# A change to a kernel

A Trainium2 kernel in raw Bass. Each change is traced through the code before it is run; then its result is given, and at the end why.

## The inputs

From the reference program:

~~~python
kernel_name = 'mk_xattn_seq_d2_seqx_r4_8bc5f0'
~~~

The reference program's inputs, by name, type and shape:

~~~text
x: float32 [16, 112, 256]
ctx_768: float32 [16, 375, 192]
L0_xattn_ln1_g: float32 [4, 256]
L0_xattn_ln1_b: float32 [4, 256]
L0_xattn_w_qkv: float32 [4, 256, 3072]
L0_xattn_w_sa_o: float32 [4, 1024, 256]
L0_xattn_b_sa_o: float32 [4, 256]
L0_xattn_ln2_g: float32 [4, 256]
L0_xattn_ln2_b: float32 [4, 256]
L0_xattn_w_q: float32 [4, 256, 1024]
L0_xattn_w_kv: float32 [4, 192, 2048]
L0_xattn_w_ca_o: float32 [4, 1024, 256]
L0_xattn_b_ca_o: float32 [4, 256]
L0_xattn_ln3_g: float32 [4, 256]
L0_xattn_ln3_b: float32 [4, 256]
L0_xattn_w_ff1: float32 [4, 256, 1024]
L0_xattn_b_ff1: float32 [4, 1024]
L0_xattn_w_ff2: float32 [4, 1024, 256]
L0_xattn_b_ff2: float32 [4, 256]
L1_xattn_W_proj: float32 [192, 256]
L1_xattn_b_proj: float32 [256]
L1_xattn_g_state: float32 [256]
L1_xattn_beta_state: float32 [256]
L1_xattn_g_input: float32 [256]
L1_xattn_beta_input: float32 [256]
L1_xattn_g_out: float32 [256]
L1_xattn_beta_out: float32 [256]
L1_xattn_W_u: float32 [512, 256]
L1_xattn_b_u: float32 [256]
L1_xattn_W_r: float32 [512, 256]
L1_xattn_b_r: float32 [256]
L1_xattn_W_n: float32 [512, 256]
L1_xattn_b_n: float32 [256]
~~~

## The kernel

This version passes the check below. Parts that the changes do not touch are left out, as marked.

~~~python
import concourse.bass as bass
from concourse import mybir
from contextlib import ExitStack
INPUTS = ['x', 'ctx_768',
          'L0_xattn_ln1_g', 'L0_xattn_ln1_b', 'L0_xattn_w_qkv', 'L0_xattn_w_sa_o', 'L0_xattn_b_sa_o',
          'L0_xattn_ln2_g', 'L0_xattn_ln2_b', 'L0_xattn_w_q', 'L0_xattn_w_kv', 'L0_xattn_w_ca_o', 'L0_xattn_b_ca_o',
          'L0_xattn_ln3_g', 'L0_xattn_ln3_b', 'L0_xattn_w_ff1', 'L0_xattn_b_ff1', 'L0_xattn_w_ff2', 'L0_xattn_b_ff2',
          'L1_xattn_W_proj', 'L1_xattn_b_proj', 'L1_xattn_g_state', 'L1_xattn_beta_state',
          'L1_xattn_g_input', 'L1_xattn_beta_input', 'L1_xattn_g_out', 'L1_xattn_beta_out',
          'L1_xattn_W_u', 'L1_xattn_b_u', 'L1_xattn_W_r', 'L1_xattn_b_r', 'L1_xattn_W_n', 'L1_xattn_b_n']
def xattn_stack_kernel(nc, x, ctx_768, ln1_g, ln1_b, w_qkv, w_sa_o, b_sa_o, ln2_g, ln2_b, w_q, w_kv, w_ca_o, b_ca_o,
                       ln3_g, ln3_b, w_ff1, b_ff1, w_ff2, b_ff2, W_proj, b_proj, g_state, beta_state,
                       g_input, beta_input, g_out, beta_out, W_u, b_u, W_r, b_r, W_n, b_n, out):
    f32 = mybir.dt.float32
    f32r = mybir.dt.float32r
    ALU = mybir.AluOpType
    ACT = mybir.ActivationFunctionType
    AX = mybir.AxisListType
    ds = bass.ds
    B, T, D = x.shape
    S, C = ctx_768.shape[1:]
    L = w_qkv.shape[0]
    INNER = w_q.shape[2]
    DH = 64
    H = INNER // DH
    HP = H // 2
    SP = S + S % 2
    KT = 3
    KC = S // KT
    CL = C - 128
    PAIRS = B // 2
    T2 = 2 * T
    BLK = 1024
    SLOTS = 4
    ROUNDS = B // 4
    SCALE = DH ** -0.5
    SCALE_OUT = float(D) ** -0.5
    EPS = 1e-5
    PHASES = 3
    SA_J, CA_J, FF_J, L1_J = 18, 38, 4, 12
    ctx = ExitStack()
    with ctx:
        def sb(name, shape, dt=f32):
            return ctx.enter_context(nc.sbuf_tensor(name, shape, dt))
        def sem(name):
            return ctx.enter_context(nc.semaphore(name))
        X = sb("X", [T, B, D])
        WH = sb("WH", [128, 8 * BLK], f32r)
        WL = sb("WL", [128, 8 * BLK], f32r)
        stage = sb("stage", [128, SLOTS, BLK])
# ... lines 51 to 62 left out
        V = sb("V", [128, 2, KT * INNER])
# ... lines 64 to 67 left out
        CT = sb("CT", [128, 2, 3, SP], f32r)
        P = sb("P", [T, 2, 4 * T])
        PT = sb("PT", [128, 2, 4 * T])
# ... lines 71 to 76 left out
        O = sb("O", [128, 2, 8 * DH])
# ... lines 78 to 82 left out
        OB = sb("OB", [T, L * PHASES, D])
        hcols = sb("hcols", [128, 4])
        LNV = 2 * L + 2
        FF_V = 6 * LNV
# ... lines 87 to 106 left out
        GO = O[0:T, 0, :].rearrange("p (v d) -> p v d", v=2)
        BP = O[0:KC, 1, 0:D]
# ... lines 109 to 112 left out
        def bank(name):
            return ctx.enter_context(nc.psum_tensor(name, [128, 512], f32))
        PJ = [bank(f"proj{i}") for i in range(2)]
        SC = [bank(f"scores{i}") for i in range(2)]
        TR = [bank(f"probsT{i}") for i in range(2)]
        OA = [bank(f"attn{i}") for i in range(2)]
        ctx_banks = [(SC[0], TR[0]), (SC[1], TR[1]), (OA[0], PJ[0]), (OA[1], PJ[1])]
        ctxT = nc.dram_tensor("ctxT_scratch", (B, 128, 3 * SP), f32).ap()
        consts_set = sem("consts_set")
        params_in = sem("params_in")
        params_turned = sem("params_turned")
        stage_in = [sem(f"stage_in{i}") for i in range(SLOTS)]
        w_split = [sem(f"w_split{i}") for i in range(SLOTS)]
        w_high = sem("w_high")
        ctx_raw_in = [sem(f"ctx_raw_in{i}") for i in range(4)]
        ctx_turned = sem("ctx_turned")
# ... lines 129 to 139 left out
        def group(prefix, names, pairs=()):
            return {**{n: sem(f"{prefix}_{n}") for n in names},
                    **{n: [sem(f"{prefix}_{n}{i}") for i in range(2)] for n in pairs}}
        sa = group("sa", ["qk_ready", "v_ready", "s_ready", "nb_ready", "exp_done", "t_ready", "o_ready",
                          "ot_ready", "ot_high", "y_ready", "dve_step"], ["pj_done", "pt_done", "o_done", "y_done"])
        ca = group("ca", ["q_ready", "v_ready", "k_high", "s_ready", "nb_ready", "exp_done", "t_ready", "o_ready",
                          "ot_ready", "ot_high", "y_ready", "dve_step", "qz_done"],
                   ["pj_done", "pt_done", "o_done", "y_done", "k_ready"])
        ff = group("ff", ["f_ready", "g_split", "y_ready", "ln_done", "dve_step"], ["pj_done", "y_done"])
        l1 = group("l1", ["xs_done", "x_ready", "tok_ready", "s_ready", "nb_ready", "exp_done", "t_ready", "o_ready",
                          "norm", "var", "rstd", "in_ready", "in_high", "in_low", "g_ready",
# ... lines 151 to 153 left out
        PRIME = 1
        primed = [*w_split, *ctx_in, *l1["out_read"], *ctx_split, *ctx_stored, *ca["k_ready"], ca["y_ready"], ff["y_ready"], ff["f_ready"],
                  sa["y_ready"], sa["v_ready"], ca["q_ready"], ca["v_ready"], ca["qz_done"], *sa["pj_done"], *sa["pt_done"], *sa["o_done"],
                  sa["exp_done"], *ca["pj_done"], *ca["pt_done"], *ca["o_done"], ca["exp_done"], *sa["y_done"], *ca["y_done"], *ff["pj_done"], *ff["y_done"], *l1["pj_done"],
                  *l1["pt_done"], l1["y_stored"]]
        class Steps:
            def __init__(self, eng, s, base, per):
                self.eng, self.s, self.base, self.per, self.n = eng, s, base, per, 0
            def __call__(self, ins, before_aggr=False):
                self.n += 1
                ins.then_inc(self.s, 1)
                self.eng.wait_ge(self.s, self.base + self.n)
                if before_aggr:
                    nc.vector.tensor_copy(spare[:, :], mhalf[0:T, 0:1])
            def close(self):
                assert self.n == self.per, (self.n, self.per)
        def rows_of(w, k, c0, n):
            return lambda lay, h: w[ds(lay, 1), k * 128 + 64 * h:k * 128 + 64 * h + 64, c0:c0 + n].rearrange(
                "l p n -> (l p) n")
        def tiles_of(w, k0, n=4):
            return lambda lay, h: w[ds(lay, 1), k0 * 128:(k0 + n) * 128, :].rearrange(
                "l (k p) n -> p (l k) n", p=128)[64 * h:64 * h + 64]
        def last_rows_of(w, c0, n):
            return lambda lay, h: w[ds(lay, 1), 128:128 + CL, c0:c0 + n].rearrange("l p n -> (l p) n")
        SA_BLOCKS = [(2, rows_of(w_qkv, 0, INNER, BLK)), (4, rows_of(w_qkv, 0, 2 * INNER, BLK)),
                     (0, rows_of(w_qkv, 0, 0, BLK)), (1, rows_of(w_qkv, 1, 0, BLK)),
                     (3, rows_of(w_qkv, 1, INNER, BLK)), (5, rows_of(w_qkv, 1, 2 * INNER, BLK)),
                     (6, tiles_of(w_sa_o, 0)), (7, tiles_of(w_sa_o, 4))]
        CA_BLOCKS = [(0, rows_of(w_q, 0, 0, BLK)), (1, rows_of(w_q, 1, 0, BLK)),
                     (2, rows_of(w_kv, 0, 0, BLK)), (4, last_rows_of(w_kv, 0, BLK)),
                     (3, rows_of(w_kv, 0, INNER, BLK)), (5, last_rows_of(w_kv, INNER, BLK)),
                     (6, tiles_of(w_ca_o, 0)), (7, tiles_of(w_ca_o, 4))]
        FF_BLOCKS = [(0, rows_of(w_ff1, 0, 0, BLK)), (1, rows_of(w_ff1, 1, 0, BLK)),
                     (3, tiles_of(w_ff2, 0)), (5, tiles_of(w_ff2, 4))]
        flat = lambda w: w.rearrange("(k p) n -> p k n", p=128)
        L1_BLOCKS = [(7, D, lambda h: W_proj[64 * h:64 * h + 64, :]), (0, D, lambda h: W_proj[128:128 + CL, :]),
                     (4, BLK, lambda h: flat(W_r)[64 * h:64 * h + 64]), (2, BLK, lambda h: flat(W_u)[64 * h:64 * h + 64]),
                     (6, BLK, lambda h: flat(W_n)[64 * h:64 * h + 64])]
        PER_LAYER = len(SA_BLOCKS) + len(CA_BLOCKS) + len(FF_BLOCKS)
        SHARED = {"sa": (2, 3, 4, 5), "ca": (14, 15), "ff": (16, 17, 18, 19)}
        LAYER_BLOCKS = SA_BLOCKS + CA_BLOCKS + FF_BLOCKS
        def last_use(n, lay):
            blk = LAYER_BLOCKS[n][0]
            if n < 8:
                if blk in (2, 4):
                    return [(ca["k_ready"][1], lay * (PAIRS * HP))]
                if blk in (6, 7):
                    return [(ca["y_ready"], lay * (PAIRS * 2))]
                if blk in (0, 1):
                    return [(ff["f_ready"], lay * (PAIRS * 4))]
                return [(ff["y_ready"], lay * (PAIRS * 2))]
            if n < 16:
                return [(sa["y_ready"], (lay + 1) * (PAIRS * 2)) if blk in (6, 7) else
                        (sa["v_ready"], (lay + 1) * (PAIRS * 4))]
            return [(ca["q_ready"], (lay + 1) * (PAIRS * 4)) if blk in (0, 1) else
                    (ca["v_ready"], (lay + 1) * (PAIRS * 12))]
        def loads(n, lay):
            return 32 * (lay * (PER_LAYER // SLOTS) + n // SLOTS + 1)
        def split_until(n, lay):
            return PRIME + lay * (PER_LAYER // SLOTS) + n // SLOTS + 1
        def highs(n, lay):
            return 2 * (lay * PER_LAYER + n + 1)
        def wcol(blk, off, n):
            return slice(blk * BLK + off, blk * BLK + off + n)
        block = ctx.enter_context(nc.Block())
        @block.sync
        def _(sp):
            def load_block(n, cols_n, src, done_before):
                sp.wait_ge(w_split[n % SLOTS], done_before)
                for h in (1, 0):
                    dst = stage[64 * h:64 * h + 64, n % SLOTS, 0:cols_n]
                    a = src(h)
                    if len(a.shape) == 3:
                        dst = dst.rearrange("p (k n) -> p k n", k=a.shape[1])
                    sp.dma_start(dst, a).then_inc(stage_in[n % SLOTS], 16)
            for s in primed:
                sp.sem_inc(s, PRIME)
            sp.wait_ge(consts_set, 1)
            sp.dma_start(X[:, :, :], x.rearrange("b t d -> t b d")).then_inc(params_in, 16)
            for n, v in enumerate((ln1_g, ln1_b, ln2_g, ln2_b, ln3_g, ln3_b)):
# ... lines 234 to 243 left out
            for ph, b in enumerate((b_sa_o, b_ca_o, b_ff2)):
                sp.dma_start(OB[:, ph:(L - 1) * PHASES + ph + 1:PHASES, :], b.partition_broadcast(T)) \
                    .then_inc(params_in, 16)
            def load_ctx(pair, b):
                sp.dma_start(CT[:, b, :, :].rearrange("p a s -> p (a s)").bitcast(f32),
                             ctxT[ds(2 * pair + b, 1), :, :].rearrange("o p n -> p (o n)")).then_inc(ctx_in[b], 16)
            with sp.Fori(0, L) as lay:
                for n in range(PER_LAYER):
                    load_block(n, BLK, lambda h: LAYER_BLOCKS[n][1](lay, h), split_until(n - SLOTS, lay))
                with sp.Fori(0, PAIRS) as pair:
                    it = lay * PAIRS + pair
                    for b in range(4):
                        sp.wait_ge(ctx_stored[b], PRIME + 16 * ROUNDS)
                    for b in range(2):
                        sp.wait_ge(ca["k_ready"][b], PRIME + (it + 1) * HP)
                        load_ctx((pair + 1) % PAIRS, b)
            sp.wait_ge(ca["ot_ready"], L * PAIRS * 4)
            sp.dma_start(BP, b_proj.partition_broadcast(KC)).then_inc(l1["vectors_in"], 16)
            sp.dma_start(GO[:, 0, :], g_out.partition_broadcast(T)).then_inc(l1["vectors_in"], 16)
            sp.dma_start(GO[:, 1, :], beta_out.partition_broadcast(T)).then_inc(l1["vectors_in"], 16)
            for m, (blk, cn, src) in enumerate(L1_BLOCKS):
                load_block(m, cn, src, split_until(m - SLOTS, L))
            with sp.Fori(0, PAIRS) as pair:
                for b in range(2):
# ... lines 268 to 274 left out
            for b in range(2):
                sp.wait_ge(ctx_in[b], PRIME + 16 * (L + 1) * PAIRS)
        @block.gpsimd
        def _(pool):
            nc.gpsimd.memset(prow[:, :], 0.0).then_inc(consts_set, 1)
            nc.gpsimd.memset(mhalf[:, :], -0.5).then_inc(consts_set, 1)
            nc.gpsimd.memset(ident[:, :], 0.0).then_inc(consts_set, 1)
            pool.wait_ge(consts_set, 3)
            nc.gpsimd.affine_select(out=ident[:, :], in_=ident[:, :], compare_op=ALU.not_equal, fill=1.0,
                                    base=0, pattern=[[-1, 128]], channel_multiplier=1).then_inc(consts_set, 1)
            for c in ctx_slots:
                nc.gpsimd.memset(c[:, :, S:SP].bitcast(f32), 0.0).then_inc(consts_set, 1)
            nc.gpsimd.memset(zeros[:, :], 0.0).then_inc(consts_set, 1)
            nc.gpsimd.memset(qzh[:, :, :, :].bitcast(f32), 0.0).then_inc(consts_set, 1)
            nc.gpsimd.memset(qzl[:, :, :, :].bitcast(f32), 0.0).then_inc(consts_set, 1)
            nc.gpsimd.memset(kz[:, :, :, :], 0.0).then_inc(consts_set, 1)
            pool.wait_ge(consts_set, 12)
            def split_block(n, blk, cols_n, loaded, high, before):
                pool.wait_ge(stage_in[n % SLOTS], loaded)
                pool.wait_ge(w_split[(n - 1) % SLOTS], before)
                half = min(cols_n, BLK // 2)
                for c in range(0, cols_n, half):
                    nc.gpsimd.tensor_tensor(WH[:, wcol(blk, c, half)], stage[:, n % SLOTS, c:c + half],
                                            zeros[:, 0:half], ALU.add).then_inc(w_high, 1)
                pool.wait_ge(w_high, high)
                nc.gpsimd.tensor_tensor(WL[:, wcol(blk, 0, cols_n)], stage[:, n % SLOTS, 0:cols_n],
                                        WH[:, wcol(blk, 0, cols_n)].bitcast(f32), ALU.subtract) \
                    .then_inc(w_split[n % SLOTS], 1)
            def layer_blocks(blocks, lay, powers):
                pool.wait_ge(ln_rstd, powers)
                for n in blocks:
                    for s, v in last_use(n, lay):
                        pool.wait_ge(s, PRIME + v)
                    split_block(n, LAYER_BLOCKS[n][0], BLK, loads(n, lay), highs(n, lay),
                                split_until(n - 1, lay))
            def power(event, src, dst, ready, done, per=1):
                pool.wait_ge(ready, event)
                nc.gpsimd.tensor_tensor(dst, src, mhalf[0:T, 0:2], ALU.pow).then_inc(done, 1)
            power(1, vare[:, :], rstd[:, :], ln_var, ln_rstd)
            with pool.Fori(0, L) as lay:
                layer_blocks((0, 1, 6, 7), lay, lay * (PHASES * PAIRS) + 1)
                with pool.Fori(0, PAIRS) as pair:
                    pool.wait_ge(w_split[7 % SLOTS], split_until(7, lay))
                    pool.wait_ge(ln_rstd, lay * (PHASES * PAIRS) + pair + 1)
                    power(lay * (PHASES * PAIRS) + pair + 2, vare[:, :], rstd[:, :], ln_var, ln_rstd)
                layer_blocks(range(8, 14), lay, lay * (PHASES * PAIRS) + PAIRS + 1)
                with pool.Fori(0, PAIRS) as pair:
                    pool.wait_ge(w_split[13 % SLOTS], split_until(13, lay))
                    it = lay * PAIRS + pair
                    pool.wait_ge(ca["qz_done"], PRIME + it * (8 * HP))
                    pool.wait_ge(ln_rstd, lay * (PHASES * PAIRS) + PAIRS + pair + 1)
                    power(lay * (PHASES * PAIRS) + PAIRS + pair + 2, vare[:, :], rstd[:, :], ln_var, ln_rstd)
                    pool.wait_ge(ln_rstd, lay * (PHASES * PAIRS) + PAIRS + pair + 2)
                    for hp in range(2 * HP):
                        b, h2 = hp // HP, hp % HP
                        if hp == 0:
                            for i in range(2):
                                pool.wait_ge(ca["pj_done"][i], PRIME + it * (CA_J // 2) + 2)
                        if hp >= 2:
                            pool.wait_ge(ca["s_ready"], it * (2 * H) + 2 * hp - 2)
                        pool.wait_ge(ca["qz_done"], PRIME + it * (8 * HP) + 4 * hp)
                        for a in range(2):
                            src = qT[64 * a:64 * a + 64, h2, b * T:(b + 1) * T]
                            nc.gpsimd.tensor_tensor(qzh[64 * a:64 * a + 64, hp % 2, a, :], src,
                                                    zeros[64 * a:64 * a + 64, 0:T], ALU.add).then_inc(ca["qz_done"], 1)
                        pool.wait_ge(ca["qz_done"], PRIME + it * (8 * HP) + 4 * hp + 2)
                        for a in range(2):
                            src = qT[64 * a:64 * a + 64, h2, b * T:(b + 1) * T]
                            nc.gpsimd.tensor_tensor(qzl[64 * a:64 * a + 64, hp % 2, a, :], src,
                                                    qzh[64 * a:64 * a + 64, hp % 2, a, :].bitcast(f32),
                                                    ALU.subtract).then_inc(ca["qz_done"], 1)
                with pool.Fori(0, PAIRS) as pair:
                    pool.wait_ge(ca["qz_done"], PRIME + (lay + 1) * (PAIRS * 8 * HP))
                    pool.wait_ge(ln_rstd, lay * (PHASES * PAIRS) + 2 * PAIRS + pair + 1)
                    power(lay * (PHASES * PAIRS) + 2 * PAIRS + pair + 2, vare[:, :], rstd[:, :], ln_var, ln_rstd)
            high = L * PER_LAYER * 2
            for m, (blk, cn, src) in enumerate(L1_BLOCKS):
                if m == 0:
                    pool.wait_ge(ln_rstd, L * (PHASES * PAIRS) + 1)
                    pool.wait_ge(ca["y_ready"], PRIME + L * PAIRS * 2)
                if m == 1:
                    pool.wait_ge(ff["f_ready"], PRIME + L * PAIRS * 4)
                high += max(1, cn // (BLK // 2))
                split_block(m, blk, cn, loads(m, L), high, split_until(m - 1, L))
            with pool.Fori(0, PAIRS) as pair:
                pool.wait_ge(w_split[4 % SLOTS], split_until(4, L))
                pool.wait_ge(ln_rstd, L * (PHASES * PAIRS) + pair + 1)
                power(L * (PHASES * PAIRS) + pair + 2, vare[:, :], rstd[:, :], ln_var, ln_rstd)
                pool.wait_ge(ln_rstd, L * (PHASES * PAIRS) + pair + 2)
                power(pair * 2 + 1, vare[:, :], rstd[:, :], l1["var"], l1["rstd"])
                pool.wait_ge(l1["rstd"], pair * 2 + 1)
                power(pair * 2 + 2, vare[:, :], rstd[:, :], l1["var"], l1["rstd"])
        @block.tensor
        def _(pe):
            def three(o, sh, sl, mh, ml, start, stop):
                nc.tensor.matmul(o, sh, mh, start=start, stop=False)
                nc.tensor.matmul(o, sh, ml, start=False, stop=False)
                return nc.tensor.matmul(o, sl, mh, start=False, stop=stop)
            def turn(o, src, n):
                return nc.tensor.transpose(o, src, ident[0:n, 0:n])
            def ln_turn(banks, event, pj=None, j=0):
                for b in range(2):
                    if pj:
                        pj(j + b)
                    pe.wait_ge(ln_xn, event * 2 + b + 1)
                    turn(banks[b][:, 0:T], xn[:, b, 0:128], T)
                    turn(banks[b][:, T:T2], xn[:, b, 128:256], T).then_inc(ln_turned, 1)
            def wait_block(n, lay):
                pe.wait_ge(w_split[n % SLOTS], split_until(n, lay))
            pe.wait_ge(consts_set, 4)
            pe.wait_ge(params_in, 16 * PARAM_DMAS)
            turn(OA[0][:, 0:128], prow[:, :], 128).then_inc(params_turned, 1)
            ln_turn(PJ, 0)
            with pe.Fori(0, ROUNDS) as i:
                for u in range(4):
                    pe.wait_ge(ctx_raw_in[u], 16 * (i + 1))
                    pe.wait_ge(ctx_split[u], PRIME + i)
                    pe.wait_ge(first_affine, 2)
                    for t in range(KT):
                        turn(ctx_banks[u][0][:, t * KC:(t + 1) * KC], craw[u][:, t, 0:128], KC)
                    for t in range(KT):
                        last = turn(ctx_banks[u][1][0:CL, t * KC:(t + 1) * KC], craw[u][:, t, 128:C], KC)
                    last.then_inc(ctx_turned, 1)
            for u in range(4):
                pe.wait_ge(ctx_split[u], PRIME + ROUNDS)
            pe.wait_ge(consts_set, 12)
            with pe.Fori(0, L) as lay:
                git0 = lay * (PHASES * PAIRS)
                with pe.Fori(0, PAIRS) as pair:
                    wait_block(4, lay)
                    for i in range(2):
                        pe.wait_ge(ff["pj_done"][i], PRIME + lay * (PAIRS * FF_J // 2))
                        pe.wait_ge(ff["y_done"][i], PRIME + lay * PAIRS)
                        pe.wait_ge(ca["exp_done"], PRIME + lay * (PAIRS * 2 * H))
                        pe.wait_ge(ca["pt_done"][i], PRIME + lay * (PAIRS * H))
                        pe.wait_ge(ca["o_done"][i], PRIME + lay * (PAIRS * 2))
                    it = lay * PAIRS + pair
                    pb = it * (SA_J // 2)
                    def pj(j):
                        pe.wait_ge(sa["pj_done"][j % 2], PRIME + pb + j // 2)
                        return PJ[j % 2]
                    def pj_out(j):
                        pe.wait_ge(sa["pj_done"][j % 2], PRIME + pb + j // 2 + 1)
                    pe.wait_ge(ln_low, git0 + pair + 1)
                    for hp in range(HP):
                        o = pj(hp)
                        for a in range(2):
                            for k in range(2):
                                w = wcol(2 * a + k, hp * 128, 128)
                                last = three(o[:, a * T2:(a + 1) * T2], WH[:, w], WL[:, w], hTh[:, k, :], hTl[:, k, :],
                                             k == 0, k == 1)
                        last.then_inc(sa["qk_ready"], 1)
                    def scores(s):
                        b = s // 4
                        for c in range(2):
                            hp = 2 * (s % 4) + c
                            last = nc.tensor.matmul(SC[s % 2][0:T, c * T2:(c + 1) * T2], qT[:, hp, b * T:(b + 1) * T],
                                                    kz[:, hp, :, b * T:(b + 1) * T], start=True, stop=True)
                        last.then_inc(sa["s_ready"], 1)
# ... lines 434 to 439 left out
                    for b in range(2):
                        for n in range(2):
                            o = pj(8 + 2 * b + n)
                            for k in range(2):
                                w = wcol(4 + k, n * 512, 512)
                                tt = slice(b * T, (b + 1) * T)
                                last = three(o[0:T, :], hTh[:, k, tt], hTl[:, k, tt], WH[:, w], WL[:, w], k == 0, k == 1)
                            last.then_inc(sa["v_ready"], 1)
                    def turn_out(i, j):
                        o = pj(j)
                        pe.wait_ge(sa["o_done"][i % 2], PRIME + it * 2 + i // 2 + 1)
                        for c in range(4):
                            last = turn(o[:, c * T:(c + 1) * T], O[0:T, i % 2, c * 128:(c + 1) * 128], T)
                        last.then_inc(sa["ot_ready"], 1)
                    def project(b, cs):
                        for c in cs:
                            w = wcol(6, c * D, D)
                            last = three(SC[b][0:T, 0:D], OTh[:, 8 * b + c, :], OTl[:, 8 * b + c, :], WH[:, w], WL[:, w],
                                         c == 0, c == HP - 1)
                        return last
                    for s in range(2, 11):
# ... lines 461 to 497 left out
                    turn_out(3, 17)
                    project(0, range(4, HP)).then_inc(sa["y_ready"], 1)
                    pj_out(16)
                    project(1, range(0, 4))
                    pj_out(17)
                    project(1, range(4, HP)).then_inc(sa["y_ready"], 1)
                with pe.Fori(0, PAIRS) as pair:
                    for i in range(2):
# ... lines 506 to 513 left out
                    def pj(j):
                        pe.wait_ge(ca["pj_done"][j % 2], PRIME + pb + j // 2)
                        return PJ[j % 2]
                    def pj_out(j):
                        pe.wait_ge(ca["pj_done"][j % 2], PRIME + pb + j // 2 + 1)
# ... lines 519 to 527 left out
                    def values(b, n):
                        t, c = n // 2, n % 2
                        tt = slice(t * KC, (t + 1) * KC)
                        o = pj(CA_JOBS[("v", b, n)])
                        w, wl = wcol(3, c * 512, 512), wcol(5, c * 512, 512)
                        three(o[0:KC, :], CT[:, b, 0, tt], CT[:, b, 1, tt], WH[:, w], WL[:, w], True, False)
                        nc.tensor.matmul(o[0:KC, :], CT[:, b, 2, tt], WH[:, wl], start=False, stop=False)
                        nc.tensor.matmul(o[0:KC, :], CT[:, b, 2, tt], WL[:, wl], start=False, stop=True) \
                            .then_inc(ca["v_ready"], 1)
                    def keys(hp):
                        b, h2 = hp // HP, hp % HP
                        o = pj(CA_JOBS[("k", hp)])
                        w, wl = wcol(2, h2 * 128, 128), wcol(4, h2 * 128, 128)
                        three(o[:, 0:SP], WH[:, w], WL[:, w], CT[:, b, 0, :], CT[:, b, 1, :], True, False)
                        nc.tensor.matmul(o[:, 0:SP], WH[:, wl], CT[:, b, 2, :], start=False, stop=False)
                        nc.tensor.matmul(o[:, 0:SP], WL[:, wl], CT[:, b, 2, :], start=False, stop=True) \
                            .then_inc(ca["k_ready"][b], 1)
                    def turn_out(i):
                        o = pj(CA_JOBS[("ot", i)])
                        pe.wait_ge(ca["o_done"][i % 2], PRIME + it * 2 + i // 2 + 1)
                        for c in range(4):
                            last = turn(o[:, c * T:(c + 1) * T], O[0:T, i % 2, c * 128:(c + 1) * 128], T)
                        last.then_inc(ca["ot_ready"], 1)
# ... lines 551 to 563 left out
                    def scores(h):
                        hp, a = h // 2, h % 2
                        if h < 2:
                            pe.wait_ge(ca["exp_done"], PRIME + it * (2 * H))
                            pe.wait_ge(ca["y_done"][h], PRIME + it)
                        if a == 0:
                            pe.wait_ge(ca["qz_done"], PRIME + it * (8 * HP) + 4 * hp + 4)
                            pj_out(CA_JOBS[("k", hp)])
                        three(SC[h % 2][0:T, 0:SP], qzh[:, hp % 2, a, :], qzl[:, hp % 2, a, :], Kh[:, hp % 2, :],
                              Kl[:, hp % 2, :], True, True).then_inc(ca["s_ready"], 1)
                    def turn_probs(h):
                        pe.wait_ge(ca["exp_done"], PRIME + it * (2 * H) + h + 1)
                        pe.wait_ge(ca["pt_done"][h % 2], PRIME + it * H + h // 2)
                        for t in range(KT):
                            last = turn(TR[h % 2][0:KC, t * T:(t + 1) * T], P[:, h % 2, t * KC:(t + 1) * KC], T)
                        last.then_inc(ca["t_ready"], 1)
# ... lines 580 to 620 left out
                with pe.Fori(0, PAIRS) as pair:
# ... lines 622 to 627 left out
                    def pj(j):
                        pe.wait_ge(ff["pj_done"][j % 2], PRIME + pb + j // 2)
                        return PJ[j % 2]
                    pe.wait_ge(ln_low, git0 + 2 * PAIRS + pair + 1)
                    for q in range(4):
                        o = pj(q)
                        for a in range(2):
                            for k in range(2):
                                w = wcol(k, (2 * q + a) * 128, 128)
                                last = three(o[:, a * T2:(a + 1) * T2], WH[:, w], WL[:, w], hTh[:, k, :], hTl[:, k, :],
                                             k == 0, k == 1)
                        last.then_inc(ff["f_ready"], 1)
                    ln_turn([SC[0], SC[1]], git0 + 2 * PAIRS + pair + 1)
                    for i in range(2):
                        wait_block(18 + i, lay)
                        pe.wait_ge(ff["y_done"][i], PRIME + it)
                    for f0, f1 in ((0, 6), (6, 8)):
                        for b in range(2):
                            for f in range(f0, f1):
                                if b == 0 and f % 2 == 0:
                                    pe.wait_ge(ff["g_split"], it * 4 + f // 2 + 1)
                                w = wcol(3 + 2 * (f // 4), (f % 4) * D, D)
                                tt = slice(b * T, (b + 1) * T)
                                last = three(OA[b][0:T, 0:D], Gh[:, f, tt], Gl[:, f, tt], WH[:, w], WL[:, w],
                                             f == 0, f == 7)
                            if f1 == 8:
                                last.then_inc(ff["y_ready"], 1)
            for i in range(2):
                pe.wait_ge(ff["pj_done"][i], PRIME + L * (PAIRS * FF_J // 2))
                pe.wait_ge(ff["y_done"][i], PRIME + L * PAIRS)
                wait_block(i, L)
            with pe.Fori(0, PAIRS) as pair:
                pb = pair * (L1_J // 2)
                def pj(j):
                    pe.wait_ge(l1["pj_done"][j % 2], PRIME + pb + j // 2)
                    return PJ[j % 2]
                def pj_out(j):
                    pe.wait_ge(l1["pj_done"][j % 2], PRIME + pb + j // 2 + 1)
# ... lines 666 to 671 left out
                for b in range(2):
                    pe.wait_ge(ctx_in[b], PRIME + 16 * (pair + L * PAIRS))
                    for m in range(2):
# ... lines 675 to 678 left out
                        nc.tensor.matmul(o[:, 0:SP], WL[:, wl], CT[:, b, 2, :], start=False, stop=True) \
                            .then_inc(l1["tok_ready"], 1)
                pe.wait_ge(ln_low, L * (PHASES * PAIRS) + pair + 1)
                def tokens(b):
                    for n, ts in enumerate(((0, 1), (2,))):
                        o = pj(5 + 2 * b + n)
                        for c, t in enumerate(ts):
                            tt = slice(t * KC, (t + 1) * KC)
                            oc = o[0:KC, c * D:(c + 1) * D]
                            w, wl = wcol(7, 0, D), wcol(0, 0, D)
                            three(oc, CT[:, b, 0, tt], CT[:, b, 1, tt], WH[:, w], WL[:, w], True, False)
                            nc.tensor.matmul(oc, CT[:, b, 2, tt], WH[:, wl], start=False, stop=False)
                            last = nc.tensor.matmul(oc, CT[:, b, 2, tt], WL[:, wl], start=False, stop=True)
                        last.then_inc(l1["tok_ready"], 1)
# ... lines 693 to 717 left out
                o_u = pj(10)
                def gate_half(o, blk, m, h, l, rows):
                    for k in range(2):
                        w = wcol(blk, (rows + k) * D + m * 128, 128)
                        last = three(o[:, m * T2:(m + 1) * T2], WH[:, w], WL[:, w], h[:, k, :], l[:, k, :],
                                     rows == 0 and k == 0, rows == 2 and k == 1)
                    return last
# ... lines 725 to 754 left out
        def _(act):
            def copy(o, i):
                return nc.scalar.activation(o, i, ACT.Copy)
            def affine_done(pj_done, base, j):
                for n in (j, j + 1):
                    act.wait_ge(pj_done[n % 2], PRIME + base + n // 2 + 1)
            def batch(i, u):
                return i * (-4) + (B - 4 + u)
            def load_raw(i, u):
                act.dma_start(craw[u], ctx_768[ds(batch(i, u), 1), :, :].rearrange("o (t p) c -> p (o t) c", p=KC)) \
                    .then_inc(ctx_raw_in[u], 16)
            def ctx_round(i, more):
                for u in range(4):
                    act.wait_ge(ctx_turned, 4 * i + u + 1)
                    act.wait_ge(ctx_stored[u], PRIME + 16 * i)
                    copy(ctx_slots[u][:, 0, 0:S], ctx_banks[u][0][:, 0:S])
                    copy(ctx_slots[u][0:CL, 2, 0:S], ctx_banks[u][1][0:CL, 0:S]).then_inc(ctx_high, 1)
                    if more:
                        load_raw(i + 1, u)
                for u in range(4):
                    act.wait_ge(ctx_split[u], PRIME + i + 1)
                    act.dma_start(ctxT[ds(batch(i, u), 1), :, :].rearrange("o p n -> p (o n)"),
                                  ctx_slots[u].rearrange("p a s -> p (a s)").bitcast(f32)).then_inc(ctx_stored[u], 16)
# ... lines 778 to 785 left out
            def split_high(blocks, lay):
                for n in blocks:
                    for s, v in last_use(n, lay):
                        act.wait_ge(s, PRIME + v)
                    act.wait_ge(stage_in[n % SLOTS], loads(n, lay))
                    act.wait_ge(w_high, highs(n - 1, lay))
                    copy(WH[:, wcol(LAYER_BLOCKS[n][0], 0, BLK)], stage[:, n % SLOTS, :]).then_inc(w_high, 2)
            with act.Fori(0, L) as lay:
                nc.scalar.activation(warm[:, :], mhalf[:, 0:1], ACT.Exp)
                split_high(SHARED["sa"], lay)
                with act.Fori(0, PAIRS) as pair:
                    it = lay * PAIRS + pair
                    pb = it * (SA_J // 2)
                    for hp in range(HP):
                        act.wait_ge(sa["qk_ready"], it * 8 + hp + 1)
                        o = PJ[hp % 2]
                        nc.scalar.activation(qT[:, hp, :], o[:, 0:T2], ACT.Copy, scale=-SCALE)
                        copy(kz[0:64, hp, 0, :], o[0:64, T2:2 * T2])
                        copy(kz[64:128, hp, 1, :], o[64:128, T2:2 * T2]).then_inc(sa["pj_done"][hp % 2], 1)
                    def out_high(i, j):
                        act.wait_ge(sa["ot_ready"], it * 4 + i + 1)
                        for u in (2, 3):
                            act.wait_ge(ctx_stored[u], PRIME + 16 * ROUNDS)
                        copy(OTh[:, 4 * i:4 * i + 4, :].rearrange("p c t -> p (c t)"), PJ[j % 2][:, 0:4 * T]) \
                            .then_inc(sa["ot_high"], 1)
# ... lines 811 to 831 left out
                with act.Fori(0, PAIRS) as pair:
# ... lines 833 to 838 left out
                    for job in CA_ORDER:
                        if job[0] == "k":
                            hp = job[1]
                            b = hp // HP
                            act.wait_ge(ca["k_ready"][b], PRIME + it * HP + hp % HP + 1)
                            copy(Kh[:, hp % 2, :], PJ[CA_JOBS[job] % 2][:, 0:SP]).then_inc(ca["k_high"], 1)
                        elif job[0] == "ln":
# ... lines 846 to 862 left out
                nc.scalar.activation(warm[:, :], mhalf[:, 0:1], ACT.Gelu)
                split_high(SHARED["ff"], lay)
                with act.Fori(0, PAIRS) as pair:
                    it = lay * PAIRS + pair
                    for q in range(4):
                        act.wait_ge(ff["f_ready"], PRIME + it * 4 + q + 1)
                        for a in range(2):
                            f = 2 * q + a
                            last = nc.scalar.activation(Gf[:, f, :], PJ[q % 2][:, a * T2:(a + 1) * T2], ACT.Gelu,
                                                        bias=pcol[:, ds(FF_V + lay * 8 + f, 1)])
                        last.then_inc(ff["pj_done"][q % 2], 1)
                    act.wait_ge(ff["ln_done"], 2 * (it + 1))
                    copy(hTh[:, :, :], hTf[:, :, :]).then_inc(ln_high, 1)
            nc.scalar.activation(warm[:, :], mhalf[:, 0:1], ACT.Exp)
            with act.Fori(0, PAIRS) as pair:
                pb = pair * (L1_J // 2)
                act.wait_ge(ff["dve_step"], L * PAIRS * FF_STEPS)
                copy(xs[:, :, :], X[:, ds(2 * pair, 2), :]).then_inc(l1["xs_done"], 1)
                act.wait_ge(l1["x_ready"], pair + 1)
# ... lines 882 to 910 left out
        def _(dve):
            def ln_stats(step, nxt):
                for b in range(2):
                    last = nc.vector.bn_stats(bst[:, b, :], X[:, ds(2 * nxt + b, 1), :].rearrange("p o d -> p (o d)"))
                step(last, before_aggr=True)
                for b in range(2):
                    last = nc.vector.bn_aggr(mv[:, b, :], bst[:, b, :])
                step(last)
                nc.vector.tensor_scalar(vare[:, :], mv[:, :, 1], EPS, None, ALU.add).then_inc(ln_var, 1)
            def ln_norm(nxt, var_value):
                dve.wait_ge(ln_rstd, var_value)
                for b in range(2):
                    nc.vector.tensor_scalar(xn[:, b, :], X[:, ds(2 * nxt + b, 1), :].rearrange("p o d -> p (o d)"),
                                            mv[:, b, 0:1], rstd[:, b:b + 1], ALU.subtract, ALU.mult).then_inc(ln_xn, 1)
            def ln_affine_to(gcol, banks, done, event):
                for b in range(2):
                    dve.wait_ge(ln_turned, event * 2 + b + 1)
                    for k in range(2):
                        ins = nc.vector.tensor_scalar(hTf[:, k, b * T:(b + 1) * T], banks[b][:, k * T:(k + 1) * T],
                                                      pcol[:, ds(gcol + k, 1)], pcol[:, ds(gcol + LNV + k, 1)],
                                                      ALU.mult, ALU.add)
                    ins.then_inc(done[b], 1)
            def split_low(blocks, lay):
                for n in blocks:
                    c = wcol(LAYER_BLOCKS[n][0], 0, BLK)
                    dve.wait_ge(w_high, highs(n, lay))
                    nc.vector.tensor_tensor(WL[:, c], stage[:, n % SLOTS, :], WH[:, c].bitcast(f32), ALU.subtract) \
                        .then_inc(w_split[n % SLOTS], 1)
            def ln_low_part(event):
                dve.wait_ge(ln_high, event + 1)
                nc.vector.tensor_tensor(hTl[:, :, :], hTf[:, :, :], hTh[:, :, :].bitcast(f32), ALU.subtract) \
                    .then_inc(ln_low, 1)
            def least(h, src, n):
                return nc.vector.tensor_reduce(nb[:, h % 2, 0:n], src, AX.X, ALU.min)
            def negmax(step, h, src, n, scale):
                step(nc.vector.reduce_max(mx[:, h % 2, 0:n], src, AX.X))
                return nc.vector.tensor_scalar(nb[:, h % 2, 0:n], mx[:, h % 2, 0:n], -scale, None, ALU.mult)
            def normalise(step, i, s, base_step, done):
                step(nc.vector.reciprocal(rinv[:, i % 2, :], rs[:, i // 2, 8 * (i % 2):8 * (i % 2) + 8]))
                nc.vector.tensor_tensor(O[0:T, i % 2, :].rearrange("p (h d) -> p h d", h=8),
                                        OA[i % 2][0:T, :].rearrange("p (h d) -> p h d", h=8),
                                        rinv[:, i % 2, :].unsqueeze(2).broadcast_to([T, 8, DH]),
                                        ALU.mult).then_inc(done, 1)
            def out_low(i, bk, s, pj_done):
                nc.vector.tensor_tensor(OTl[:, 4 * i:4 * i + 4, :].rearrange("p c t -> p (c t)"),
                                        PJ[bk][:, 0:4 * T],
                                        OTh[:, 4 * i:4 * i + 4, :].rearrange("p c t -> p (c t)").bitcast(f32),
                                        ALU.subtract).then_inc(pj_done[bk], 1)
            def residual(step, bt, y, slot, read, added):
                xb = X[:, ds(bt, 1), :].rearrange("p o d -> p (o d)")
                nc.vector.tensor_tensor(xb, y[0:T, 0:D], xb, ALU.add).then_inc(read, 1)
                dve.wait_ge(read, PRIME + added)
                step(nc.vector.tensor_tensor(xb, xb, OB[:, ds(slot, 1), :].rearrange("p o d -> p (o d)"), ALU.add))
            dve.wait_ge(consts_set, 4)
            dve.wait_ge(params_in, 16 * PARAM_DMAS)
            dve.wait_ge(params_turned, 1)
            nc.vector.tensor_copy(pcol[:, :], OA[0][:, 0:128]).then_inc(first_step, 1)
            dve.wait_ge(first_step, 1)
            nc.vector.tensor_scalar(hcols[:, :], cols[:, 6:10], 0.5, None, ALU.mult)
            step = Steps(dve, first_step, 1, 2)
            ln_stats(step, 0)
            step.close()
            ln_norm(0, 1)
            ln_affine_to(0, PJ, [first_affine, first_affine], 0)
            ln_low_part(0)
            with dve.Fori(0, ROUNDS) as i:
                for u, c in enumerate(ctx_slots):
                    dve.wait_ge(ctx_high, 4 * i + u + 1)
                    nc.vector.tensor_tensor(c[:, 1, 0:S], ctx_banks[u][0][:, 0:S], c[:, 0, 0:S].bitcast(f32), ALU.subtract)
                    nc.vector.tensor_tensor(c[CL:2 * CL, 2, 0:S], ctx_banks[u][1][0:CL, 0:S],
                                            c[0:CL, 2, 0:S].bitcast(f32), ALU.subtract).then_inc(ctx_split[u], 1)
            with dve.Fori(0, L) as lay:
                split_low(SHARED["sa"], lay)
                with dve.Fori(0, PAIRS) as pair:
                    it = lay * PAIRS + pair
                    event = lay * (PHASES * PAIRS) + pair + 1
                    nxt = (pair + 1) % PAIRS
                    gcol = 2 * lay + (pair + 1) // PAIRS * (2 * LNV)
                    step = Steps(dve, sa["dve_step"], it * SA_STEPS, SA_STEPS)
                    def sa_negmax(s):
                        dve.wait_ge(sa["s_ready"], it * 8 + s + 1)
                        least(s, SC[s % 2][0:T, 0:4 * T].rearrange("p (c t) -> p c t", c=4), 4) \
                            .then_inc(sa["nb_ready"], 1)
                    ln_stats(step, nxt)
                    ln_norm(nxt, event + 1)
                    for s in range(2):
                        sa_negmax(s)
                    for n in range(4):
                        j = 8 + n
                        dve.wait_ge(sa["v_ready"], PRIME + it * 4 + n + 1)
                        nc.vector.tensor_copy(V[0:T, n // 2, (n % 2) * 512:(n % 2) * 512 + 512], PJ[j % 2][0:T, :]) \
                            .then_inc(sa["pj_done"][j % 2], 1)
                    for s in range(2, 11):
                        if s < 8:
                            sa_negmax(s)
                        g = s - 2
                        if 0 <= g < 8:
                            dve.wait_ge(sa["t_ready"], it * 8 + g + 1)
                            nc.vector.tensor_copy(PT[0:T, g % 2, :], TR[g % 2][0:T, 0:4 * T]) \
                                .then_inc(sa["pt_done"][g % 2], 1)
# ... lines 1011 to 1024 left out
                    for b in range(2):
                        dve.wait_ge(sa["y_ready"], PRIME + it * 2 + b + 1)
                        residual(step, 2 * pair + b, SC[b], lay * PHASES, sa["y_done"][b], it + 1)
                    step.close()
                split_low(SHARED["ca"], lay)
                with dve.Fori(0, PAIRS) as pair:
                    it = lay * PAIRS + pair
                    event = lay * (PHASES * PAIRS) + PAIRS + pair + 1
                    nxt = (pair + 1) % PAIRS
                    gcol = 2 * LNV + 2 * lay + (pair + 1) // PAIRS * (2 * LNV)
# ... lines 1035 to 1037 left out
                    for job in CA_ORDER:
# ... lines 1039 to 1044 left out
                        elif job[0] == "k":
                            hp = job[1]
                            dve.wait_ge(ca["k_high"], it * (2 * HP) + hp + 1)
                            nc.vector.tensor_tensor(Kl[:, hp % 2, :], PJ[bk][:, 0:SP], Kh[:, hp % 2, :].bitcast(f32),
                                                    ALU.subtract).then_inc(ca["pj_done"][bk], 1)
                        elif job[0] == "s":
                            h = job[1]
# ... lines 1052 to 1062 left out
                        elif job[0] == "otlow":
                            dve.wait_ge(ca["ot_high"], it * 4 + job[1] + 1)
                            out_low(job[1], CA_JOBS[("ot", job[1])] % 2, 0, ca["pj_done"])
                        elif job[0] == "y" and job[2][-1] == HP - 1:
                            dve.wait_ge(ca["y_ready"], PRIME + it * 2 + job[1] + 1)
                            residual(step, 2 * pair + job[1], SC[job[1]], lay * PHASES + 1, ca["y_done"][job[1]], it + 1)
                    step.close()
                split_low(SHARED["ff"], lay)
                with dve.Fori(0, PAIRS) as pair:
                    it = lay * PAIRS + pair
                    event = lay * (PHASES * PAIRS) + 2 * PAIRS + pair + 1
                    nxt = (pair + 1) % PAIRS
                    gcol = 4 * LNV + 2 * lay - (pair + 1) // PAIRS * (4 * LNV - 2)
                    step = Steps(dve, ff["dve_step"], it * FF_STEPS, FF_STEPS)
                    ln_stats(step, nxt)
                    for q in range(4):
                        dve.wait_ge(ff["pj_done"][q % 2], PRIME + it * (FF_J // 2) + q // 2 + 1)
                        step(nc.vector.tensor_copy(Gh[:, 2 * q:2 * q + 2, :], Gf[:, 2 * q:2 * q + 2, :]))
                        nc.vector.tensor_tensor(Gl[:, 2 * q:2 * q + 2, :], Gf[:, 2 * q:2 * q + 2, :],
                                                Gh[:, 2 * q:2 * q + 2, :].bitcast(f32), ALU.subtract).then_inc(ff["g_split"], 1)
                        if q == 0:
                            ln_norm(nxt, event + 1)
                    ln_affine_to(gcol, SC, (ff["ln_done"], ff["ln_done"]), event)
                    ln_low_part(event)
                    for b in range(2):
                        dve.wait_ge(ff["y_ready"], PRIME + it * 2 + b + 1)
                        residual(step, 2 * pair + b, OA[b], lay * PHASES + 2, ff["y_done"][b], it + 1)
                    step.close()
            with dve.Fori(0, PAIRS) as pair:
                event = L * (PHASES * PAIRS) + pair + 1
                step = Steps(dve, l1["dve_step"], pair * L1_STEPS, L1_STEPS)
                dve.wait_ge(l1["vectors_in"], 48)
# ... lines 1095 to 1115 left out
                for b in range(2):
                    nc.vector.tensor_scalar(routed[:, b, :], routed[:, b, :], mv[:, b, 0:1], rstd[:, b:b + 1],
                                            ALU.subtract, ALU.mult).then_inc(l1["norm"], 1)
                for b in range(2):
                    dve.wait_ge(l1["in_ready"], pair * 2 + b + 1)
# ... lines 1121 to 1124 left out
                dve.wait_ge(l1["in_high"], pair + 1)
                nc.vector.tensor_tensor(inTl, inT, inTh.bitcast(f32), ALU.subtract).then_inc(l1["in_low"], 1)
                pb = pair * (L1_J // 2)
                dve.wait_ge(l1["pj_done"][1], PRIME + pb + 9 // 2 + 1)
                step(nc.vector.tensor_scalar(rT, rT, 0.5, 0.5, ALU.mult, ALU.add))
                step(nc.vector.tensor_tensor(rp, rT, hTf[:, :, :], ALU.mult))
                step(nc.vector.tensor_copy(rph, rp))
                nc.vector.tensor_tensor(rpl, rp, rph.bitcast(f32), ALU.subtract).then_inc(l1["rp_split"], 1)
                dve.wait_ge(l1["pj_done"][0], PRIME + pb + 10 // 2 + 1)
                step(nc.vector.tensor_scalar(uT, uT, 0.5, 0.5, ALU.mult, ALU.add))
# ... lines 1135 to 1172 left out
def _ca_jobs(order):
    at, n = {}, 4
    for job in order:
        if job[0] in ("v", "k", "ot"):
            at[job] = n
            n += 1
        if job[0] == "ln":
            at[job] = n
            n += 2
    assert n == 38, n
    return at
CA_ORDER = _ca_order()
CA_JOBS = _ca_jobs(CA_ORDER)
SA_STEPS, CA_STEPS_DVE, FF_STEPS, L1_STEPS = 8, 8, 8, 26
PARAM_DMAS = 1 + 6 + 2 + 1 + 6 + 3
def kernel(**inputs):
# ... lines 1189 to 1193 left out
    for name in INPUTS:
        a = np.ascontiguousarray(inputs[name])
        arrays[name] = a
        args.append(nc.dram_tensor(name, a.shape, mybir.dt.from_np(a.dtype), kind="ExternalInput").ap())
    shape = inputs['x'].shape
    args.append(nc.dram_tensor("out", shape, mybir.dt.float32, kind="ExternalOutput").ap())
# ... lines 1200 to 1203 left out
~~~

## The check

Each version is built for the chip and then run in the instruction-level simulator with its race detector on. The run must end, and the outputs must be finite and agree with the reference within bounds. A version can fail by a data race, a semaphore race, a deadlock, NaN or inf, wrong values, a read of memory that it has not written, or a refusal by the build. The simulator fills memory that was never written with NaN and refuses most reads of bytes that still belong to an earlier tile. The race detector takes semaphore waits and drains, with what follows from them, as order. Queue order serves between TensorE's matmuls and transposes, except in the row-tile case below; on another engine it does not order a compute instruction's write after an earlier compute instruction's read, whatever the distance. It also counts as data races, when nothing orders them, two engines on one PSUM bank and 32-partition quadrant, reads included; two matmuls from different row tiles of one tiling mode into one bank and quadrant; and two Pool instructions in which different Q7 cores both read or both write the same 16 partitions, the cores being counted from each operand's start partition. A wait on an engine's compute instruction covers its earlier compute instructions. Most reads of SBUF or PSUM bytes last written under another tensor's name are refused, padding included.

## Change 1, to the kernel above

~~~diff
--- before.py
+++ after.py
@@ -190,7 +190,8 @@
                      (4, BLK, lambda h: flat(W_r)[64 * h:64 * h + 64]), (2, BLK, lambda h: flat(W_u)[64 * h:64 * h + 64]),
                      (6, BLK, lambda h: flat(W_n)[64 * h:64 * h + 64])]
         PER_LAYER = len(SA_BLOCKS) + len(CA_BLOCKS) + len(FF_BLOCKS)
-        SHARED = {"sa": (2, 3, 4, 5), "ca": (14, 15), "ff": (16, 17, 18, 19)}
+        SHARED = {"sa": (1, 2, 3, 4, 5), "ca": (14, 15), "ff": (18, 19)}
+        LOW_BY_POOL = (1, 2, 3)
         LAYER_BLOCKS = SA_BLOCKS + CA_BLOCKS + FF_BLOCKS
         def last_use(n, lay):
             blk = LAYER_BLOCKS[n][0]
@@ -203,6 +204,8 @@
                     return [(ff["f_ready"], lay * (PAIRS * 4))]
                 return [(ff["y_ready"], lay * (PAIRS * 2))]
             if n < 16:
+                if blk in (0, 1, 2, 3):
+                    return [(sa["qk_ready"], (lay + 1) * (PAIRS * HP) - PRIME)]
                 return [(sa["y_ready"], (lay + 1) * (PAIRS * 2)) if blk in (6, 7) else
                         (sa["v_ready"], (lay + 1) * (PAIRS * 4))]
             return [(ca["q_ready"], (lay + 1) * (PAIRS * 4)) if blk in (0, 1) else
@@ -312,7 +315,13 @@
                 nc.gpsimd.tensor_tensor(dst, src, mhalf[0:T, 0:2], ALU.pow).then_inc(done, 1)
             power(1, vare[:, :], rstd[:, :], ln_var, ln_rstd)
             with pool.Fori(0, L) as lay:
-                layer_blocks((0, 1, 6, 7), lay, lay * (PHASES * PAIRS) + 1)
+                layer_blocks((0,), lay, lay * (PHASES * PAIRS) + 1)
+                for n in LOW_BY_POOL:
+                    c = wcol(LAYER_BLOCKS[n][0], 0, BLK)
+                    pool.wait_ge(w_high, highs(n, lay))
+                    nc.gpsimd.tensor_tensor(WL[:, c], stage[:, n % SLOTS, :], WH[:, c].bitcast(f32), ALU.subtract) \
+                        .then_inc(w_split[n % SLOTS], 1)
+                layer_blocks((6, 7), lay, lay * (PHASES * PAIRS) + 1)
                 with pool.Fori(0, PAIRS) as pair:
                     pool.wait_ge(w_split[7 % SLOTS], split_until(7, lay))
                     pool.wait_ge(ln_rstd, lay * (PHASES * PAIRS) + pair + 1)
@@ -343,6 +352,7 @@
                             nc.gpsimd.tensor_tensor(qzl[64 * a:64 * a + 64, hp % 2, a, :], src,
                                                     qzh[64 * a:64 * a + 64, hp % 2, a, :].bitcast(f32),
                                                     ALU.subtract).then_inc(ca["qz_done"], 1)
+                layer_blocks((16, 17), lay, lay * (PHASES * PAIRS) + 2 * PAIRS + 1)
                 with pool.Fori(0, PAIRS) as pair:
                     pool.wait_ge(ca["qz_done"], PRIME + (lay + 1) * (PAIRS * 8 * HP))
                     pool.wait_ge(ln_rstd, lay * (PHASES * PAIRS) + 2 * PAIRS + pair + 1)
@@ -401,6 +411,7 @@
             with pe.Fori(0, L) as lay:
                 git0 = lay * (PHASES * PAIRS)
                 with pe.Fori(0, PAIRS) as pair:
+                    wait_block(3, lay)
                     wait_block(4, lay)
                     for i in range(2):
                         pe.wait_ge(ff["pj_done"][i], PRIME + lay * (PAIRS * FF_J // 2))
@@ -980,7 +991,7 @@
                     nc.vector.tensor_tensor(c[CL:2 * CL, 2, 0:S], ctx_banks[u][1][0:CL, 0:S],
                                             c[0:CL, 2, 0:S].bitcast(f32), ALU.subtract).then_inc(ctx_split[u], 1)
             with dve.Fori(0, L) as lay:
-                split_low(SHARED["sa"], lay)
+                split_low([n for n in SHARED["sa"] if n not in LOW_BY_POOL], lay)
                 with dve.Fori(0, PAIRS) as pair:
                     it = lay * PAIRS + pair
                     event = lay * (PHASES * PAIRS) + pair + 1
~~~

### Trace

1. The hunks, in order.
- `SHARED`: ScalarE's `split_high` gains n=1 and loses n=16, 17. VectorE's "ff" list becomes 18, 19. `LOW_BY_POOL = (1, 2, 3)` is new.
- `last_use`: for n in 8..15 with blk 0..3, the wait moves from `sa["v_ready"]` to `sa["qk_ready"]`.
- Pool, SA part: n=0 whole, then WL of n=1, 2, 3 behind `w_high`, then n=6, 7. Touches WL, WH, stage, `w_split`.
- Pool, FF part: `layer_blocks((16, 17), ...)` after the CA loop. Touches WH/WL blk 0, 1 and stage slots 0, 1.
- PE: `wait_block(3, lay)` added.
- VectorE: the SA `split_low` keeps n=4, 5.

2. Table. n=0..7 are blk 2, 4, 0, 1, 3, 5, 6, 7. n=8..15 are blk 0, 1, 2, 4, 3, 5, 6, 7. n=16..19 are blk 0, 1, 3, 5. The slot is n % 4. `highs(n, 0) = 2(n+1)`, and `split_until(n, 0) = 2 + n//4`. INNER is 1024 (BLK columns per q, k, v part), so HP = 8, matching `it * 8 + hp + 1`.

3. `w_high` in the SA part, lay 0. Pool n=0 makes two +1 and waits for 2. ScalarE n=1 waits `highs(0)` = 2 and adds 2, giving 4. Then n=2..5 give 6, 8, 10, 12. Pool's lows wait for 4, 6, 8, each reached by exactly that block's copy. Is there a cycle through the stage? ScalarE n=4 needs load 4, which waits `w_split[0] >= 2` (Pool n=0); n=5 needs Pool's low of n=1. Neither needs n=4 or 5. Pool n=6 waits `w_split[1] >= split_until(5) = 3`, made by VectorE's low of n=5, which follows `w_high` 12. Pool's increments to 13, 14 therefore stay behind ScalarE's. Each slot still receives five `w_split` increments per layer.

4. WL writes by Pool for n=1, 2, 3: are earlier readers done? ScalarE waits `last_use(n)` before the copy, and Pool waits on that copy's `w_high`. The order carries over, as it did for VectorE.

5. Neighbours on Pool. The Trainium skill, "GPSIMD Engine Reference", warns that consecutive Pool instructions are no barrier between Q7 cores. The low of n=0 and the lows of n=1, 2, 3 have no wait among them. All operands start at partition 0 over 128 partitions, so each core keeps its own 16, and the columns are disjoint. Before n=1 stands `pool.wait_ge(ln_rstd, powers)`, which covers `power`. The operands are SBUF only, in the form of `split_block`.

6. PE and the SA weights. The q/k loop reads `wcol(2 * a + k, ...)`, blk 0..3, that is n=2, 3, 0, 4. `wait_block(3)` is `w_split[3] >= 2`, Pool's low of n=3, which covers the earlier Pool lows of n=0, 1, 2. `wait_block(4)` covers n=4 from VectorE. The v loop reads blk 4 (n=1, covered) and blk 5 (n=5, VectorE, producer unchanged; its PE wait would sit in lines 434 to 439, left out).

7. `last_use` with `qk_ready`. Pool waits `PRIME + (lay+1)*PAIRS*8 - PRIME`, and `sa["qk_ready"]` is not in `primed`. The value is the layer's last q/k increment, attached to the last matmul that reads blk 0..3 in SA. It applies to n=8, 9, 10, 12. n=11 and n=13 (blk 4, 5) keep `v_ready`. For n=8 Pool has already waited `w_split[3] >= split_until(7)` in the pair loop. This hunk closes.

8. Pool n=16, 17. n=16 waits `ca["q_ready"]` in full, `stage_in[0] >= 160`, and `w_split[3] >= split_until(15) = 5` from VectorE's low of n=15, which follows `w_high` 32. Pool raises 33, 34 and, after `w_split[0] >= 6`, 35, 36. ScalarE n=18 waits `highs(17)` = 36. At lay 1, n=0 waits `split_until(-1, 1) = 1 + 5 - 1 + 1 = 6` on slot 3, VectorE's n=19. The counts agree, and no cycle appears: loads 16, 17 need only n=12, 13. Before n=16, the last `qzl` subtract reads `qT[64:128]` and `qzh[64:128]` with no `qz_done` wait yet. The next instruction reads `stage` and `zeros[:, 0:half]`. The last readers of `zeros[64:128, 0:T]` are the `qzh` adds, which start at partition 64, so cores counted from that start differ. The line `pool.wait_ge(ca["qz_done"], ... + 4 * hp + 2)` covers those adds. The unwaited `qzl` pair shares no tensor with the split. No race arises here.

9. PE reading blk 0, 1 in FF. `w = wcol(k, (2 * q + a) * 128, 128)` reads WH and WL of n=16, 17. Previously VectorE wrote WL of n=16..19 before its FF loop. The printed wait is `pe.wait_ge(ln_low, git0 + 2 * PAIRS + pair + 1)`. `ln_low_part(e)` raises `ln_low` to e+1, so pair 0 needs event `git0 + 2*PAIRS`, issued in VectorE's last CA pair, before `split_low(SHARED["ff"])`. That wait never covered the FF weights, so the passing version holds its weight wait in lines 622 to 627, which are left out. The printed `wait_block(18 + i, lay)` comes after the ff1 matmuls. `w_split` is incremented per slot by whichever engine writes the low. A wait on n=17 (`w_split[1] >= 6`) is met by Pool's low of n=17, which follows Pool's `w_split[0] >= 6` wait on n=16. Any wait on 17 that sufficed before thus covers both blocks now, and the diff keeps both slot counts.

10. Waits that leave with the removed blocks. ScalarE loses `ca["q_ready"]` and `stage_in` for n=16, 17. Its first FF action is now n=18: `v_ready`, then `w_high >= 36`, which inherits Pool's `q_ready` wait. VectorE's n=18 low waits `w_high >= 38` and inherits the same. VectorE loses the lows of n=2, 3 and their waits at 6, 8; its n=4 wait at 10 is later. Pool loses WH of n=1, with `ff["y_ready"]`-type waits absent there (n=1 used `ca["k_ready"][1]`). Pool still inherits that through `w_high >= 4`.

11. blk 4 (n=1) at lay ≥ 1. The last readers are `keys`, via `wcol(4, ...)`. ScalarE now waits `ca["k_ready"][1] >= PRIME + lay*PAIRS*HP`, the same condition Pool used. Stage slot 1 is refilled for n=5 only after `w_split[1] >= split_until(1, lay)`, Pool's low, which follows ScalarE's read of the slot.

12. L1 tail. `high = L*40` equals `highs(19, L-1)`. m=0 waits `w_split[3] >= split_until(-1, L)`, VectorE's n=19, unchanged. No memory is allocated by the change.

13. Weighing. The `w_high` and `w_split` sequences keep their values, each handover between engines is gated, and no cycle was found. The riskiest new access is PE's read of WL blk 0, 1 now written by Pool, closed by `wait_block(3, lay)`. Next is Pool's overwrite of blk 0..3 behind `sa["qk_ready"]`, closed by its count. A residual possibility is a data race in the FF weight wait of step 9. The forecast is a pass.

Verdict before the run: it passes the check (chance of passing: 77 in 100).

### Result

The version failed with a data race.

~~~text
RaceCondition: Serialization hazard (Pool instruction with Q7 core 0 reading SBUF partitions 64-79 then Pool instruction with Q7 core 4 reading SBUF partitions 64-79): the earlier instruction is Pool instruction #576 and engine Pool is only synchronized with Pool instructions through #574 when the current instruction issues; two Q7 cores both reading, or both writing, the same 16 SBUF partitions at the same time can corrupt data and hang the Pool engine (seen on trn2 hardware). Make the Pool engine wait for the earlier instruction's completion before it issues the current one.
Earlier instruction:
I-854 :  PL TensorTensor out=[dt.float32r@qzl_set+29008:[[448, 64], [1, 112]]] in=[dt.float32@qT_set+116368:[[1792, 64], [1, 112]], dt.float32@qzh_set+29008:[[448, 64], [1, 112]]] op=AluOpType.subtract  update:S[ca_qz_done]++1
Current instruction:
I-865 :  PL TensorTensor wait:S[w_split3]>=R[Pool_tmp_609] out=[dt.float32r@WH_set:[[8192, 128], [1, 512]]] in=[dt.float32@stage_set:[[4096, 128], [1, 512]], dt.float32@zeros_set:[[512, 128], [1, 512]]] op=AluOpType.add  update:S[w_high]++1
~~~

## Trying a fix

The earlier line is Pool's last `qzl` subtract (a = 1), reading `qT[64:128]` and `qzh[64:128]`. Counted from its start partition, core 0 reads 64-79. The current line is the first WH add of n=16, reading `stage` and `zeros` from partition 0, so core 4 reads 64-79. The last `qz_done` wait, `+ 4 * hp + 2`, covers only the `qzh` adds: order reaches #574, the two subtracts are likely #575 and #576. The added `layer_blocks((16, 17), ...)` put 128-partition work ahead of the next loop's full wait. Step 8 saw the gap but compared tensors; the hazard goes by partitions. A repair must cover both subtracts before n=16. One layer adds `PAIRS * 8 * HP`, so the same full count is needed before the call. Other added Pool work follows instructions starting at partition 0.

~~~diff
--- before.py
+++ after.py
@@ -353,4 +353,5 @@
                                                     qzh[64 * a:64 * a + 64, hp % 2, a, :].bitcast(f32),
                                                     ALU.subtract).then_inc(ca["qz_done"], 1)
+                pool.wait_ge(ca["qz_done"], PRIME + (lay + 1) * (PAIRS * 8 * HP))
                 layer_blocks((16, 17), lay, lay * (PHASES * PAIRS) + 2 * PAIRS + 1)
                 with pool.Fori(0, PAIRS) as pair:
~~~

Pool now waits for every `qzl` subtract of the layer before n=16 reads `stage`. The 16 passes per pair add four each, exactly `8 * HP`, so the count is reachable from Pool's own finished work and no cycle arises. No memory is added. What remains is a second fault hidden behind the first, chiefly in the FF weight wait of PE that is left out, or in the moved SA blocks at the next layer. A pass is likely. Chance of passing: 85 in 100.

The patched version passed the check.

The run confirms that the full `qz_done` wait closes the race and that no second fault hid behind it in the simulator; the patched version was not run on a chip. It cures the fault and keeps the whole change. Strictly, only the a = 1 subtract had to be covered: the a = 0 one starts at partition 0, so its cores agree with those of the add, and a wait on the later subtract covers it as well. It gives up the overlap of the last subtracts with the first add of n=16. The left-out PE wait, named in the forecast as a risk, raised no objection. The same wait in the next Pool loop now adds nothing.

## Why change 1 failed

The rule comes from the check: two unsynchronised Pool instructions conflict when different Q7 cores both read, or both write, the same 16 partitions, whatever tensors they touch. Before the change, the next Pool instruction after the subtracts stood behind the next loop's full `qz_done` wait. The `ln_rstd` wait in `layer_blocks` reaches only a `power` issued before the subtracts, and what Pool issued before that `power`. The run shows the detector's refusal, not harm done by this program.

The trace in hindsight. Step 8 reached the pair and dismissed it: "The unwaited `qzl` pair shares no tensor with the split. No race arises here." It applied the Q7 rule only within one tensor, and so followed `zeros` alone. The same step had noted the missing wait and that a start at 64 shifts the cores. Setting that against the 128-partition `stage` read would have shown the conflict. The full wait printed just below the inserted line showed what had been bypassed.

Step 13 says nothing of order within Pool, so its forecast of a pass rested on step 8's false dismissal. The `w_high`, `w_split` and `stage_in` counts of steps 3 and 8 recount correctly. The residual doubt of steps 9 and 13, the FF weight wait, stands equally in the patched version, which keeps n=16, 17 on Pool, and the check did not object there.

To carry over. When a Pool instruction is inserted or moved, compare its operands' start partitions with those of every earlier Pool instruction not yet waited on. If the starts differ so that different cores both read, or both write, the same 16 partitions, the check needs a completion wait or an explicit drain even when no tensor is shared.
